# A change to a kernel

A Trainium2 kernel in raw Bass. Each change is traced through the code before it is run; then its result is given, and at the end why.

## The inputs

The reference program's inputs, by name, type and shape:

~~~text
x: float32 [2, 2048, 512]
itok_B_0_7: int32 [2]
condB_tauraws: float32 [2]
cond_256: float32 [2, 128]
condB_bn2: float32 [2]
cond_1024: float32 [2, 512]
L0_cond_weight: float32 [8, 512, 512]
L0_cond_bias: float32 [8, 512]
L1_cond_tau_ctx: float32 []
L1_cond_Wg: float32 [512, 1024]
L1_cond_bg: float32 [512]
L1_cond_Wn1: float32 [128, 512]
L1_cond_bn1: float32 [128]
L1_cond_Wsoma: float32 [512, 512]
L1_cond_bsoma: float32 [512]
L1_cond_Wtemp: float32 [512, 512]
L1_cond_btemp: float32 [512]
L1_cond_Wout: float32 [512, 512]
L1_cond_gamma: float32 [512]
L1_cond_beta: float32 [512]
~~~

## The kernel

This version passes the check below. Parts that the changes do not touch are left out, as marked.

~~~python
from contextlib import ExitStack
import concourse.bass as bass
from concourse import mybir
P = 128
E = 512
KT = E // P
N = 512
D = 2
BATCH = 2
SEQ = 2048
TPB = SEQ // N
TILES = BATCH * TPB
HI, LO = 0, 1
# ... lines 14 to 18 left out
CTX_ORDER = (2, 3, 0, 1)
# ... lines 20 to 23 left out
V_BG, V_BSOMA, V_BTEMP, V_BN1, V_BLEND = 0, 4, 8, 12, 13
V_COLS = 21
S_COLS = 1 + D
def build(nc, x_t, ids, w_subj, b_subj, w_g, w_n1, w_n2, w_soma, w_temp, w_out, vecs, scal, bn_2, gamma, beta, out):
    mod_dram = nc.dram_tensor("mod_rows", (D * N,), F32).ap()
    out_v = out.rearrange("b (t j p) e -> (b t) j p e", p=P, j=KT)
    with ExitStack() as ctx:
        def sb(name, shape, dt=F32):
            return ctx.enter_context(nc.sbuf_tensor(name, shape, dt))
        def sem(name):
            return ctx.enter_context(nc.semaphore(name))
        wl0 = sb("wl0", [P, KT, 2, E], F32R)
        wg = sb("wg", [P, 2 * KT, 2, E], F32R)
        wn1 = sb("wn1", [P, 1, 2, E], F32R)
        wn2 = sb("wn2", [P, 2, P], F32R)
        wsoma = sb("wsoma", [P, KT, 2, E], F32R)
# ... lines 40 to 42 left out
        ys = sb("ys", [P, KT, 2, N], F32R)
        cts = sb("cts", [P, KT + 2, 2, N], F32R)
        h1s = sb("h1s", [P, 2, N], F32R)
        xraw = sb("xraw", [P, KT, N])
        y = sb("y", [P, KT, N])
        soma = sb("soma", [P, KT, N])
        res = sb("res", [P, KT, E])
        th = sb("th", [P, 2, N])
        tr0 = sb("tr0", [P, 2, N])
        tr1 = sb("tr1", [P, N])
        h1 = sb("h1", [P, N])
        mod_row = sb("mod_row", [D, N])
# ... lines 55 to 59 left out
        vec = sb("vec", [P, V_COLS])
        half_b = sb("half_b", [P, V_BN1])
        bsubj = sb("bsubj", [P, BATCH, KT])
# ... lines 63 to 67 left out
        half_bn2 = sb("half_bn2", [D, 1])
# ... lines 69 to 73 left out
        blend = sb("blend", [P, D, KT])
# ... lines 75 to 77 left out
        tr_last = sb("tr_last", [P, D, KT])
# ... lines 79 to 82 left out
        idt = sb("idt", [1, BATCH], mybir.dt.int32)
        psA = ctx.enter_context(nc.psum_tensor("psA", [P, KT, N], F32))
        psB = ctx.enter_context(nc.psum_tensor("psB", [P, KT, N], F32))
        ids_in, small_in, bsubj_in, affine_in = (sem(f"{n}_in") for n in ("ids", "small", "bsubj", "affine"))
        x0_in = [sem(f"x0_in{c}") for c in range(KT)]
        x_in = sem("x_in")
        w1_in = sem("w1_in")
# ... lines 90 to 95 stand in the diff
        w1_hi, w1_lo = sem("w1_hi"), sem("w1_lo")
        n2_hi, n2_done = sem("n2_hi"), sem("n2_done")
        setup = sem("setup")
        mh_done = sem("mh_done")
        exp_ready, exp_done = sem("exp_ready"), sem("exp_done")
        xh, xl = sem("xh"), sem("xl")
# ... lines 102 to 108 stand in the diff
        mod_sent, mod_done = sem("mod_sent"), sem("mod_done")
        soma_done = sem("soma_done")
        g_th, gated = sem("g_th"), sem("gated")
        trace = sem("trace")
        blended, bl_hi, bl_lo = sem("blended"), sem("bl_hi"), sem("bl_lo")
        t_th, sg_raw, sg_hi, sg_lo = sem("t_th"), sem("sg_raw"), sem("sg_hi"), sem("sg_lo")
        turned, res_in, res_beta = sem("turned"), sem("res_in"), sem("res_beta")
        ln_stats, ln_mv, ln_centred, ln_eps, ln_rstd, result = (
            sem(f"ln_{n}") for n in ("stats", "mv", "centred", "eps", "rstd", "result"))
        def need(eng, semaphore, count):
            if not (isinstance(count, int) and count <= 0):
                eng.wait_ge(semaphore, count)
        def bits(ap):
            return ap.bitcast(F32)
        slices = ([("subj", k, wl0[:, k], 1.0) for k in range(KT)]
                  + [(w_n1, 0, wn1[:, 0], 1.0)]
                  + [(w_soma, k, wsoma[:, k], 1.0) for k in range(KT)]
                  + [(w_g, k, wg[:, k], 1.0) for k in range(2 * KT)]
                  + [(w_temp, k, wtemp[:, k], 1.0) for k in range(KT)]
                  + [(w_out, k, wout[:, k], 0.5) for k in range(KT)])
# ... lines 129 to 134 stand in the diff
        RES_DMAS = KT // PAIR * QUADS
        def tr_slot(c):
            return KT + c if c < 2 else c - 2
        @block.sync
        def _(sp):
            sp.dma_start(idt[:], ids).then_inc(ids_in, 16)
            def load_x0(c):
# ... lines 142 to 159 stand in the diff
                sp.wait_ge(xl, n * KT)
                sp.dma_start(xraw[:], x_t[bass.ds(n, 1)].rearrange("a p k t -> p (a k) t")).then_inc(x_in, 16)
            def store(n):
                for j in range(KT):
                    sp.wait_ge(result, n * KT + j + 1)
                    sp.dma_start(out_v[bass.ds(n, 1), j].rearrange("a p e -> p (a e)"), res[:, j]).then_inc(stored, 16)
            def spread_mod(n):
                need(sp, mod_two, n + 1)
                sp.dma_start(mod_dram.rearrange("(d n) -> d n", d=D), mod_row[:]).then_inc(mod_sent, 16)
                need(sp, mod_sent, (n + 1) * 16)
                need(sp, blended, n * KT)
                sp.dma_start(mod[:].rearrange("p d n -> p (d n)"), mod_dram.partition_broadcast(P)).then_inc(mod_done, 16)
            def residual(n):
                for i in range(KT // PAIR):
                    need(sp, turned, n * KT + (i + 1) * PAIR)
# ... lines 175 to 183 stand in the diff
                spread_mod(n + 1)
                residual(n + 1)
            sp.wait_ge(xl, 4 * KT)
            sp.dma_start(xraw[:], w_subj[bass.ds(sid[1], 1)].rearrange("s k p e -> p (s k) e")).then_inc(w1_in, 16)
            store(2)
            spread_mod(3)
            sp.wait_ge(w1_lo, KT)
            load_x(4)
            residual(3)
            load_x(5)
# ... lines 194 to 196 left out
            with sp.Fori(4, 6) as n:
                load_x(n + 2)
# ... lines 199 to 205 left out
            sp.wait_ge(stored, TILES * KT * 16)
        @block.tensor
        def _(pe):
            def split_mm(dst, w, a, start, stop):
                pe.matmul(dst, w[HI], a[HI], start=start, stop=False)
                pe.matmul(dst, w[HI], a[LO], start=False, stop=False)
                return pe.matmul(dst, w[LO], a[HI], start=False, stop=stop)
            def cols(w, k, o):
                return [w[:, k, h, o * P:(o + 1) * P] for h in (HI, LO)]
            def pair(a, k):
                return [a[:, k, h] for h in (HI, LO)]
            def weights(count):
                pe.wait_ge(w_lo, count)
            def first_subject_layer():
                for k in range(KT - 1):
                    pe.wait_ge(w_hi, AT_L0 + k + 1)
                    pe.wait_ge(xl, k + 1)
                    for o in range(KT):
                        pe.matmul(psB[:, o], cols(wl0, k, o)[HI], xs_sgs[:, k, HI], start=k == 0, stop=False)
                        pe.matmul(psB[:, o], cols(wl0, k, o)[HI], xs_sgs[:, k, LO], start=False, stop=False)
                    weights(AT_L0 + k + 1)
                    for o in range(KT):
                        pe.matmul(psB[:, o], cols(wl0, k, o)[LO], xs_sgs[:, k, HI], start=False, stop=False)
                weights(AT_L0 + KT)
                pe.wait_ge(xl, KT)
                for o in range(KT):
                    split_mm(psB[:, o], cols(wl0, KT - 1, o), pair(xs_sgs, KT - 1), False, True).then_inc(l0_mm, 1)
            def subject_layer(n):
                need(pe, soma_done, n * KT)
                for k in range(KT):
                    need(pe, xl, n * KT + k + 1)
                    for o in range(KT):
                        if k == 0 and o == 2:
                            need(pe, mod_th, n)
# ... lines 240 to 281 stand in the diff
                        weights(AT_TEMP + k + 1)
                    need(pe, bl_lo, n * KT + k + 1)
                    for o in range(KT):
                        if k == 0:
                            need(pe, g_th, n * KT + o + 1)
                        m = split_mm(psA[:, o], cols(wtemp, k, o), pair(cts, tr_slot(k)), k == 0, k == KT - 1)
                        if k == KT - 1:
                            m.then_inc(t_mm, 1)
            def output_layer(n, early):
                def with_high(k, j):
                    a = xs_sgs[:, k, HI, j * P:(j + 1) * P]
                    pe.matmul(psA[:, j], a, wout[:, k, HI], start=k == 0, stop=False)
                    pe.matmul(psA[:, j], a, wout[:, k, LO], start=False, stop=False)
                def with_low(k, j):
                    return pe.matmul(psA[:, j], xs_sgs[:, k, LO, j * P:(j + 1) * P], wout[:, k, HI],
                                     start=False, stop=k == KT - 1)
                for k, row_tiles in enumerate(early):
# ... lines 299 to 307 left out
                for j in range(KT):
                    for k in range(KT):
                        if k >= len(early) or j not in early[k]:
                            with_high(k, j)
# ... lines 312 to 318 stand in the diff
                    subject_layer(n + 1)
                temporal_layer(n, first)
                if not last:
                    hidden(n + 1)
                if first:
                    weights(END)
                output_layer(n, early=(range(KT), range(2) if last else range(KT)))
                if not last:
                    modulation(n + 1)
                    soma_layer(n + 1)
            pe.wait_ge(ident_done, 1)
            for _ in range(WARM_UPS):
# ... lines 331 to 340 stand in the diff
            step(3, boundary=True)
            with pe.Fori(4, TILES - 1) as n:
                step(n)
            step(TILES - 1, last=True)
        @block.scalar
        def _(act):
            act.dma_start(vec[:], vecs).then_inc(small_in, 16)
            act.dma_start(sca[:], scal.partition_broadcast(P)).then_inc(small_in, 16)
# ... lines 349 to 360 stand in the diff
                for c in range(KT):
                    act.activation(xs_sgs[:, c, HI], xraw[:, c], ACT.Copy).then_inc(xh, 1)
            def high_y0():
# ... lines 364 to 369 stand in the diff
                for o in range(KT):
                    need(act, l0_mm, n * KT + o + 1)
                    act.activation(y[:, o], psB[:, o], ACT.Identity, bias=bsubj[:, b, o:o + 1])
                    act.activation(ys[:, o, HI], psB[:, o], ACT.Identity, bias=bsubj[:, b, o:o + 1]).then_inc(y_hi, 1)
            def split_ctx(n, some):
                for i in some:
                    need(act, ctx_raw, n * KT + i + 1)
                    if i == 0:
                        need(act, g_mm, n * KT)
                    if i == 2:
# ... lines 380 to 401 stand in the diff
                    need(act, t_mm, n * KT)
# ... lines 403 to 408 stand in the diff
                    need(act, g_mm, n * KT + o + 1)
                    if o >= 2:
                        need(act, blended, n * KT + o - 1)
                    act.activation(th[:, o % 2], psA[:, o], ACT.Tanh, bias=half_b[:, V_BG + o:V_BG + o + 1], scale=0.5)\
                       .then_inc(g_th, 1)
                    if o >= 1:
                        split_blend(n, o - 1)
                    if o == 1 and late_x is not None:
                        split_x(late_x)
                split_blend(n, KT - 1)
            def temporal_gates(n):
                def gate(i):
                    need(act, t_mm, n * KT + i + 1)
                    if i < 2:
                        need(act, blended, n * KT + i + 3)
                    else:
                        need(act, res_in, (n + 1) * RES_DMAS * 16)
                    act.activation(gate_slots[i], psA[:, i], ACT.Tanh,
                                   bias=half_b[:, V_BTEMP + i:V_BTEMP + i + 1], scale=0.5).then_inc(t_th, 1)
                def high(i):
                    need(act, sg_raw, n * KT + i + 1)
                    act.activation(xs_sgs[:, i, HI], gate_slots[i], ACT.Copy).then_inc(sg_hi, 1)
                gate(0)
                gate(1)
                high(0)
                gate(2)
                gate(3)
# ... lines 436 to 441 stand in the diff
                        act.wait_ge(diag_done, KT + k + 1)
                        if k == 0:
                            need(act, l0_mm, n * KT + KT)
                        act.activation(wl0[:, k, HI], xraw[:, k], ACT.Copy).then_inc(w1_hi, 1)
                    gates(n, late_x=n + 1)
                else:
                    if not last:
                        split_x(n + 1)
                    gates(n)
                if not last:
                    make_y(n + 1, b_next)
                    split_ctx(n + 1, (0, 1))
                temporal_gates(n)
                if not last:
                    hidden(n + 1)
                    split_ctx(n + 1, (2, 3))
                    modulation(n + 1)
                    soma_act(n + 1)
            def high_x0(k):
                act.wait_ge(x0_in[k], 16)
                act.activation(xs_sgs[:, k, HI], xraw[:, k], ACT.Copy).then_inc(xh, 1)
            high_x0(0)
            for k in range(KT):
                split_weight(k)
                if k + 1 < KT:
                    high_x0(k + 1)
                if k == KT - 2:
                    act.wait_ge(exp_ready, 1)
                    act.activation(exps[:], sca[:], ACT.Exp).then_inc(exp_done, 1)
                    act.activation(bexp[:], bexp[:], ACT.Exp).then_inc(exp_done, 1)
                    act.activation(unused[:], sca[:, 0:1], ACT.Gelu)
            for i in range(AT_N1, AT_SOMA + 3):
                split_weight(i)
# ... lines 475 to 501 stand in the diff
            with act.Fori(4, TILES - 1) as n:
                step(n, 1)
            step(TILES - 1, 1, last=True)
        @block.gpsimd
        def _(pool):
            def add_beta(n):
                need(pool, sg_lo, n * KT + KT)
                need(pool, res_in, (n + 1) * RES_DMAS * 16)
                for j in range(KT):
                    pool.tensor_tensor(res[:, j], res[:, j], beta_b[:], ALU.add).then_inc(res_beta, 1)
            def inv_std(n):
                need(pool, result, n * KT)
                for j in range(KT):
                    need(pool, ln_mv, n * KT + j + 1)
                    pool.tensor_tensor(veps[:, j:j + 1], mv[:, j, 1:2], eps[:], ALU.add).then_inc(ln_eps, 1)
                    need(pool, ln_eps, n * KT + j + 1)
                    pool.tensor_tensor(rstd[:, j:j + 1], veps[:, j:j + 1], minus_half[:], ALU.pow).then_inc(ln_rstd, 1)
            pool.memset(ident[:], 0.0).then_inc(ident_zero, 1)
            pool.wait_ge(ident_zero, 1)
            pool.affine_select(out=ident[:], in_=ident[:], compare_op=ALU.not_equal, fill=1.0, base=0,
                               pattern=[[-1, P]], channel_multiplier=1).then_inc(ident_done, 1)
# ... lines 523 to 531 stand in the diff
                inv_std(n)
            step(0)
            with pool.Fori(1, TILES) as n:
                step(n)
        @block.vector
        def _(dve):
            def stt(dst, a, s, b, op0, op1):
                return dve.scalar_tensor_tensor(out=dst, in0=a, scalar=s, in1=b, op0=op0, op1=op1)
            def minus(dst, a, hi):
                return dve.tensor_tensor(dst, a, bits(hi), ALU.subtract)
            links = [0]
            const = sem("const")
# ... lines 544 to 547 left out
            def small_constants():
# ... lines 549 to 557 left out
                dve.tensor_scalar(half_bn2[:], bn2[:], 0.5, None, ALU.mult)
                dve.tensor_scalar(half_b[:], vec[:, 0:V_BN1], 0.5, None, ALU.mult).then_inc(setup, 1)
            def decays_and_blend():
                link(dve.tensor_copy(w2wide[:, 0:D], w2raw[:]))
                dve.tensor_copy(wn2[:, HI], w2wide[:]).then_inc(n2_hi, 1)
                dve.wait_ge(n2_hi, 1)
                minus(wn2[:, LO], w2wide[:], wn2[:, HI]).then_inc(n2_done, 1)
                dve.wait_ge(exp_done, 2)
                link(dve.tensor_scalar(exps[:], exps[:], 1.0, None, ALU.add))
                link(dve.reciprocal(decay[:], exps[:]))
                link(dve.tensor_tensor(bsum[:], bexp[:, 0], bexp[:, 1], ALU.add))
                link(dve.reciprocal(bsum[:], bsum[:]))
                for d in range(D):
                    link(stt(blend[:, d], bexp[:, d], 0.25, bsum[:], ALU.mult, ALU.mult))
            def add_identity(buf, k):
                block_k = buf[:, k * P:(k + 1) * P]
# ... lines 574 to 584 stand in the diff
                    minus(xs_sgs[:, c, LO], xraw[:, c], xs_sgs[:, c, HI]).then_inc(xl, 1)
            def y_low(n):
                for o in range(KT):
                    need(dve, y_hi, n * KT + o + 1)
                    minus(ys[:, o, LO], y[:, o], ys[:, o, HI]).then_inc(y_lo, 1)
            def low_y0():
                for o in range(KT):
                    dve.wait_ge(y_hi, o + 1)
                    stt(ys[:, o, LO], psB[:, o], bsubj[:, 0, o:o + 1], bits(ys[:, o, HI]), ALU.add, ALU.subtract)\
                        .then_inc(y_lo, 1)
            def context(n, some):
                if 0 in some:
                    need(dve, ctx_kept, n * KT)
                    need(dve, bl_lo, n * KT)
                else:
                    need(dve, ctx_lo, n * KT + 2)
                for i in some:
                    c = CTX_ORDER[i]
                    dve.tensor_tensor_scan(tr0[:, c % 2], decay[:, 0:1].to_broadcast([P, N]), y[:, c],
                                           ctx_last[:, c:c + 1], ALU.mult, ALU.add).then_inc(ctx_raw, 1)
                for i in some:
                    c = CTX_ORDER[i]
                    need(dve, ctx_raw, n * KT + i + 1)
                    dve.tensor_copy(ctx_last[:, c:c + 1], tr0[:, c % 2, N - 1:N]).then_inc(ctx_kept, 1)
                    need(dve, ctx_hi, n * KT + i + 1)
                    minus(cts[:, c, LO], tr0[:, c % 2], cts[:, c, HI]).then_inc(ctx_lo, 1)
            def hidden(n):
                need(dve, h1_hi, n + 1)
                minus(h1s[:, LO], h1[:], h1s[:, HI]).then_inc(h1_lo, 1)
            def modulation(n):
                need(dve, mod_th, n + 1)
                dve.tensor_scalar(mod_row[:], mod_row[:], 2.0, None, ALU.add).then_inc(mod_two, 1)
            def blend_low(n, c):
                need(dve, bl_hi, n * KT + c + 1)
                minus(cts[:, tr_slot(c), LO], tr0[:, c % 2], cts[:, tr_slot(c), HI]).then_inc(bl_lo, 1)
            def turn(n, i):
                if i == 0:
                    need(dve, stored, n * KT * 16)
                else:
                    need(dve, res_in, n * RES_DMAS * 16 + i * QUADS * 16)
                for j in range(PAIR):
# ... lines 626 to 632 stand in the diff
                need(dve, blended, n * KT)
                need(dve, ctx_lo, n * KT + KT)
                for c in range(KT):
                    s = c % 2
                    base = n * KT * STEPS + c * STEPS
                    need(dve, g_th, n * KT + c + 1)
                    if c >= 1:
                        need(dve, blended, n * KT + c)
                    stt(th[:, s], th[:, s], 1.0, y[:, c], ALU.add, ALU.mult).then_inc(gated, 1)
                    need(dve, gated, n * KT + c + 1)
                    if c >= 2:
                        need(dve, bl_lo, n * KT + c - 1)
                    stt(tr0[:, s], th[:, s], blend[:, 0, c:c + 1], mod[:, 0], ALU.mult, ALU.mult).then_inc(trace, 1)
                    stt(tr1[:], th[:, s], blend[:, 1, c:c + 1], mod[:, 1], ALU.mult, ALU.mult).then_inc(trace, 1)
                    if c >= 1:
                        blend_low(n, c - 1)
                    for d, buf in enumerate((tr0[:, s], tr1[:])):
                        dve.wait_ge(trace, base + d + 1)
                        dve.tensor_tensor_scan(buf, decay[:, 1 + d:2 + d].to_broadcast([P, N]), buf,
                                               tr_last[:, d, c:c + 1], ALU.mult, ALU.add).then_inc(trace, 1)
                    for d, buf in enumerate((tr0[:, s], tr1[:])):
                        dve.wait_ge(trace, base + D + d + 1)
                        dve.tensor_copy(tr_last[:, d, c:c + 1], buf[:, N - 1:N]).then_inc(trace, 1)
                    dve.wait_ge(trace, base + D + D + 1)
# ... lines 657 to 662 stand in the diff
            def soma_gate(n):
                need(dve, soma_done, n * KT + KT)
                for c in range(KT + 1):
                    if c < KT:
                        need(dve, t_th, n * KT + c + 1)
                        stt(gate_slots[c], gate_slots[c], 1.0, soma[:, c], ALU.add, ALU.mult).then_inc(sg_raw, 1)
                    if c >= 1:
                        need(dve, sg_hi, n * KT + c)
                        minus(xs_sgs[:, c - 1, LO], gate_slots[c - 1], xs_sgs[:, c - 1, HI]).then_inc(sg_lo, 1)
            def norm(n, last=False):
                def stats_of(j):
                    need(dve, o_mm, n * KT + j + 1)
                    dve.bn_stats(stats[:, j], psA[:, j]).then_inc(ln_stats, 1)
                def aggregate(j):
                    dve.bn_aggr(mv[:, j], stats[:, j]).then_inc(ln_mv, 1)
                def centre(j):
                    need(dve, ln_mv, n * KT + j + 1)
                    stt(normed[:, j % 2], psA[:, j], mv[:, j, 0:1], gamma_b[:], ALU.subtract, ALU.mult)\
                        .then_inc(ln_centred, 1)
# ... lines 682 to 717 left out
                finish(3)
            def second_weights_low():
                for k in range(KT):
                    dve.wait_ge(w1_hi, k + 1)
# ... lines 722 to 734 stand in the diff
                soma_gate(n)
                if not last:
                    hidden(n + 1)
                    context(n + 1, (2, 3))
                norm(n, last)
                if not last:
                    modulation(n + 1)
            dve.wait_ge(ident_done, 1)
            for k in range(KT):
                dve.wait_ge(stage_in[k], 16)
                add_identity(stage[k], k)
                x_low(0, (k,))
                split_weight(k)
                if k == 1:
                    small_constants()
            for i in range(AT_N1, AT_SOMA + 3):
                split_weight(i)
            dve.wait_ge(bsubj_in, 16 * BATCH)
            low_y0()
            split_weight(AT_SOMA + 3)
            split_weight(AT_G)
            decays_and_blend()
# ... lines 757 to 772 stand in the diff
            for k in range(KT):
                add_identity(xraw[:, k], k)
            step(3, boundary=True)
            dve.wait_ge(trace, TPB * KT * 6)
            link(dve.memset(tr_last[:], 0.0))
            with dve.Fori(4, TILES - 1) as n:
                step(n)
            step(TILES - 1, last=True)
def kernel(x, itok_B_0_7, condB_tauraws, cond_256, condB_bn2, cond_1024, L0_cond_weight, L0_cond_bias,
# ... lines 782 to 786 left out
    def tiled(a, axis):
        a = np.moveaxis(np.asarray(a), axis, -1)
        a = a.reshape(*a.shape[:-1], -1, QUADS, KT, QP).swapaxes(-3, -2).reshape(a.shape)
# ... lines 790 to 795 left out
    subj = tiled(tiled(L0_cond_weight, 1), 2)
    arrays = {
        "x_t": np.ascontiguousarray(tiled(x, 2).reshape(TILES, N, KT, P).transpose(0, 3, 2, 1)),
        "ids": np.asarray(itok_B_0_7).reshape(1, BATCH),
        "w_subj": np.ascontiguousarray(subj.transpose(0, 2, 1).reshape(subj.shape[0], KT, P, E)),
        "b_subj": np.ascontiguousarray(tiled(L0_cond_bias, 1).reshape(-1, KT, P).transpose(0, 2, 1)),
# ... lines 802 to 822 left out
~~~

## The check

Each version is built for the chip and then run in the instruction-level simulator with its race detector on. The run must end, and the outputs must be finite and agree with the reference within bounds. A version can fail by a data race, a semaphore race, a deadlock, NaN or inf, wrong values, a read of memory that it has not written, or a refusal by the build. The simulator fills memory that was never written with NaN and refuses most reads of bytes that still belong to an earlier tile.

## Change 1, to the kernel above

~~~diff
--- before.py
+++ after.py
@@ -90,6 +90,7 @@
         stored = sem("stored")
         SLOTS = 8
         stage_in = [sem(f"stage_in{s}") for s in range(SLOTS)]
+        late_in = [sem(f"late_in{k}") for k in range(KT)]
         ident_zero, ident_done = sem("ident_zero"), sem("ident_done")
         diag_done = sem("diag_done")
         w_hi, w_lo = sem("w_hi"), sem("w_lo")
@@ -102,7 +103,7 @@
         l0_mm, g_mm, t_mm, s_mm, o_mm = (sem(f"{n}_mm") for n in ("l0", "g", "t", "s", "o"))
         n1_mm, mod_mm = sem("n1_mm"), sem("mod_mm")
         y_hi, y_lo = sem("y_hi"), sem("y_lo")
-        y0_sum = sem("y0_sum")
+        y0_full = sem("y0_full")
         ctx_raw, ctx_hi, ctx_lo, ctx_kept = (sem(f"ctx_{n}") for n in ("raw", "hi", "lo", "kept"))
         h1_hi, h1_lo = sem("h1_hi"), sem("h1_lo")
         mod_th, mod_two = sem("mod_th"), sem("mod_two")
@@ -129,6 +130,13 @@
         AT_L0, AT_N1, AT_SOMA, AT_G, AT_TEMP, AT_OUT = 0, 4, 5, 9, 17, 21
         END = len(slices)
         stage = [res[:, 0], res[:, 1], res[:, 2], res[:, 3], th[:, 0], th[:, 1], normed[:, 0], normed[:, 1]]
+        def staged(i):
+            if i < AT_TEMP:
+                return stage[i % SLOTS], stage_in[i % SLOTS], 16 * (i // SLOTS + 1)
+            if i < AT_OUT:
+                s = (i - AT_TEMP + 1) % KT
+                return stage[s], stage_in[s], 64 if s == 0 else 48
+            return xraw[:, i - AT_OUT], late_in[i - AT_OUT], 16
         block = ctx.enter_context(nc.Block())
         gate_slots = [th[:, 0], th[:, 1], normed[:, 0], normed[:, 1]]
         turning = normed[:].rearrange("p i e -> p (i e)").rearrange("p (b i c) -> p b i c", b=P // QP, i=PAIR)
@@ -142,18 +150,30 @@
                 sp.dma_start(xraw[:, c], x_t[0, :, c]).then_inc(x0_in[c], 16)
             load_x0(0)
             sp.wait_ge(ids_in, 16)
-            sid = [sp.value_load(idt[0:1, b:b + 1], min_val=0, max_val=w_subj.shape[0] - 1) for b in range(BATCH)]
-            for i, (src, k, _, _) in enumerate(slices):
+            sid = [sp.value_load(idt[0:1, 0:1], min_val=0, max_val=w_subj.shape[0] - 1)]
+            def load_weight(i):
+                src, k, _, _ = slices[i]
+                rows_k = w_subj[bass.ds(sid[0], 1), k].rearrange("s p e -> p (s e)") if src == "subj" else src[k]
+                buf, landed, _ = staged(i)
+                sp.dma_start(buf, rows_k).then_inc(landed, 16)
+            for k in range(KT):
+                load_weight(k)
+                if k + 1 < KT:
+                    load_x0(k + 1)
+            load_weight(AT_N1)
+            sid.append(sp.value_load(idt[0:1, 1:2], min_val=0, max_val=w_subj.shape[0] - 1))
+            for b in range(BATCH):
+                sp.dma_start(bsubj[:, b], b_subj[bass.ds(sid[b], 1)].rearrange("s p k -> p (s k)"))\
+                  .then_inc(bsubj_in, 16)
+            for i in range(AT_SOMA, AT_TEMP):
                 if i >= SLOTS:
                     sp.wait_ge(w_lo, i - SLOTS + 1)
-                rows_k = w_subj[bass.ds(sid[0], 1), k].rearrange("s p e -> p (s e)") if src == "subj" else src[k]
-                sp.dma_start(stage[i % SLOTS], rows_k).then_inc(stage_in[i % SLOTS], 16)
-                if i + 1 < KT:
-                    load_x0(i + 1)
-                if i == AT_N1:
-                    for b in range(BATCH):
-                        sp.dma_start(bsubj[:, b], b_subj[bass.ds(sid[b], 1)].rearrange("s p k -> p (s k)"))\
-                          .then_inc(bsubj_in, 16)
+                load_weight(i)
+            sp.wait_ge(xl, KT)
+            sp.dma_start(xraw[:], x_t[1]).then_inc(x_in, 16)
+            for i in range(AT_TEMP, AT_OUT):
+                sp.wait_ge(w_lo, AT_TEMP if i == AT_OUT - 1 else i - SLOTS + 1)
+                load_weight(i)
             sp.dma_start(gamma_b[:], gamma.partition_broadcast(P)).then_inc(affine_in, 16)
             sp.dma_start(beta_b[:], beta.partition_broadcast(P)).then_inc(affine_in, 16)
             def load_x(n):
@@ -175,9 +195,12 @@
                     for q in range(QUADS):
                         sp.dma_start(res[:, i * PAIR:(i + 1) * PAIR, q * P:(q + 1) * P],
                                      turning[q * QP:(q + 1) * QP]).then_inc(res_in, 16)
-            load_x(1)
             spread_mod(0)
+            sp.wait_ge(xl, 2 * KT)
+            for i in range(AT_OUT, END):
+                load_weight(i)
             residual(0)
+            sp.wait_ge(w_lo, END)
             with sp.Fori(0, 2) as n:
                 load_x(n + 2)
                 store(n)
@@ -240,42 +263,63 @@
                         m = split_mm(psB[:, o], cols(wl0, k, o), pair(xs_sgs, k), k == 0, k == KT - 1)
                         if k == KT - 1:
                             m.then_inc(l0_mm, 1)
-            def hidden(n):
+            def hidden(n, bank=psB[:, 0]):
                 for k in range(KT):
                     need(pe, y_lo, n * KT + k + 1)
-                    m = split_mm(psB[:, 0], [wn1[:, 0, h, k * P:(k + 1) * P] for h in (HI, LO)], pair(ys, k),
+                    m = split_mm(bank, [wn1[:, 0, h, k * P:(k + 1) * P] for h in (HI, LO)], pair(ys, k),
                                  k == 0, k == KT - 1)
                 m.then_inc(n1_mm, 1)
-            def modulation(n):
+            def modulation(n, bank=psB[:, 2]):
                 need(pe, h1_lo, n + 1)
-                split_mm(psB[:, 2], [wn2[:, h] for h in (HI, LO)], [h1s[:, h] for h in (HI, LO)],
+                split_mm(bank, [wn2[:, h] for h in (HI, LO)], [h1s[:, h] for h in (HI, LO)],
                          True, True).then_inc(mod_mm, 1)
-            def soma_layer(n, first=False):
+            def soma_layer(n):
                 for o in range(KT):
                     if o == 1:
                         need(pe, h1_hi, n + 1)
                     if o >= 2:
                         need(pe, soma_done, n * KT + o - 1)
                     for k in range(KT):
-                        if first and o == 0:
-                            weights(AT_SOMA + k + 1)
                         m = split_mm(psB[:, 1 - o % 2], cols(wsoma, k, o), pair(ys, k), k == 0, k == KT - 1)
                     m.then_inc(s_mm, 1)
-            def gate_layer(n, first=False):
-                for o in range(KT):
+            def first_soma_layer():
+                for o in range(KT):
+                    pe.wait_ge(y0_full, o + 1)
+                    for k in range(KT):
+                        if o == 0:
+                            weights(AT_SOMA + k + 1)
+                        m = split_mm(psB[:, o], cols(wsoma, k, o), pair(ys, k), k == 0, k == KT - 1)
+                    m.then_inc(s_mm, 1)
+                    if o == 1:
+                        pe.wait_ge(n2_done, 1)
+                        modulation(0, psA[:, 2])
+            def gate_of_y(o):
+                for k in range(KT):
+                    split_mm(psA[:, o], cols(wg, k, o), pair(ys, k), k == 0, False)
+            def gate_of_ctx(n, o):
+                for i, k in enumerate(CTX_ORDER):
                     if o == 0:
-                        need(pe, ln_centred, n * KT)
-                    for k in range(KT):
-                        if first and o == 0:
-                            weights(AT_G + k + 1)
-                        split_mm(psA[:, o], cols(wg, k, o), pair(ys, k), k == 0, False)
-                    for i, k in enumerate(CTX_ORDER):
-                        if o == 0:
-                            need(pe, ctx_lo, n * KT + i + 1)
-                            if first:
-                                weights(AT_G + 2 * KT)
-                        m = split_mm(psA[:, o], cols(wg, KT + k, o), pair(cts, k), False, i == KT - 1)
-                    m.then_inc(g_mm, 1)
+                        need(pe, ctx_lo, n * KT + i + 1)
+                    m = split_mm(psA[:, o], cols(wg, KT + k, o), pair(cts, k), False, i == KT - 1)
+                m.then_inc(g_mm, 1)
+            def gate_layer(n):
+                need(pe, ln_centred, n * KT)
+                for o in range(KT):
+                    gate_of_y(o)
+                    gate_of_ctx(n, o)
+            def first_gate_layer():
+                weights(AT_G + KT)
+                gate_of_y(0)
+                gate_of_y(1)
+                weights(AT_G + 2 * KT)
+                gate_of_ctx(0, 0)
+                gate_of_ctx(0, 1)
+                pe.wait_ge(mod_th, 1)
+                gate_of_y(2)
+                gate_of_ctx(0, 2)
+                pe.wait_ge(h1_hi, 1)
+                gate_of_y(3)
+                gate_of_ctx(0, 3)
             def temporal_layer(n, first=False):
                 for k in range(KT):
                     if first:
@@ -312,7 +356,10 @@
                             m = with_low(k, j)
                     m.then_inc(o_mm, 1)
             def step(n, first=False, last=False, boundary=False):
-                gate_layer(n, first)
+                if first:
+                    first_gate_layer()
+                else:
+                    gate_layer(n)
                 if boundary:
                     pe.wait_ge(w1_lo, KT)
                 if not last:
@@ -331,10 +378,8 @@
                 pe.matmul(psA[:, 0, 0:P], ident[:], ident[:], start=True, stop=True)
             first_subject_layer()
             weights(AT_N1 + 1)
-            hidden(0)
-            soma_layer(0, first=True)
-            pe.wait_ge(n2_done, 1)
-            modulation(0)
+            hidden(0, psA[:, 3])
+            first_soma_layer()
             step(0, first=True)
             with pe.Fori(1, 3) as n:
                 step(n)
@@ -349,12 +394,13 @@
             act.dma_start(w2raw[:], w_n2).then_inc(small_in, 16)
             act.dma_start(bn2[:], bn_2).then_inc(small_in, 16)
             def split_weight(i):
+                buf, landed, count = staged(i)
                 if i < KT:
                     act.wait_ge(diag_done, i + 1)
                 else:
-                    act.wait_ge(stage_in[i % SLOTS], 16 * (i // SLOTS + 1))
+                    act.wait_ge(landed, count)
                 _, _, dst, scale = slices[i]
-                act.activation(dst[:, HI], stage[i % SLOTS], ACT.Copy, scale=scale).then_inc(w_hi, 1)
+                act.activation(dst[:, HI], buf, ACT.Copy, scale=scale).then_inc(w_hi, 1)
             def split_x(n):
                 need(act, x_in, n * 16)
                 need(act, o_mm, (n - 1) * KT)
@@ -364,6 +410,10 @@
                 for o in range(KT):
                     act.wait_ge(l0_mm, o + 1)
                     act.activation(ys[:, o, HI], psB[:, o], ACT.Identity, bias=bsubj[:, 0, o:o + 1]).then_inc(y_hi, 1)
+            def full_y0():
+                for o in range(KT):
+                    act.wait_ge(y_lo, o + 1)
+                    act.activation(y[:, o], psB[:, o], ACT.Identity, bias=bsubj[:, 0, o:o + 1]).then_inc(y0_full, 1)
             def make_y(n, b):
                 need(act, gated, n * KT)
                 need(act, turned, n * KT)
@@ -380,22 +430,26 @@
                         need(act, t_mm, n * KT)
                     c = CTX_ORDER[i]
                     act.activation(cts[:, c, HI], tr0[:, c % 2], ACT.Copy).then_inc(ctx_hi, 1)
-            def hidden(n):
+            def hidden(n, bank=psB[:, 0]):
                 need(act, n1_mm, n + 1)
                 need(act, h1_lo, n)
                 need(act, mod_mm, n)
-                act.activation(h1[:], psB[:, 0], ACT.Gelu, bias=vec[:, V_BN1:V_BN1 + 1])
-                act.activation(h1s[:, HI], psB[:, 0], ACT.Gelu, bias=vec[:, V_BN1:V_BN1 + 1]).then_inc(h1_hi, 1)
-            def modulation(n):
+                act.activation(h1[:], bank, ACT.Gelu, bias=vec[:, V_BN1:V_BN1 + 1])
+                act.activation(h1s[:, HI], bank, ACT.Gelu, bias=vec[:, V_BN1:V_BN1 + 1]).then_inc(h1_hi, 1)
+            def modulation(n, bank=psB[:, 2]):
                 need(act, mod_done, n * 16)
                 need(act, mod_mm, n + 1)
-                act.activation(mod_row[:], psB[0:D, 2], ACT.Tanh, bias=half_bn2[:], scale=0.5).then_inc(mod_th, 1)
-            def soma_act(n, some=range(KT)):
+                act.activation(mod_row[:], bank[0:D], ACT.Tanh, bias=half_bn2[:], scale=0.5).then_inc(mod_th, 1)
+            def soma_act(n):
                 need(act, sg_raw, n * KT)
-                for o in some:
+                for o in range(KT):
                     need(act, s_mm, n * KT + o + 1)
                     act.activation(soma[:, o], psB[:, 1 - o % 2], ACT.Gelu, bias=vec[:, V_BSOMA + o:V_BSOMA + o + 1])\
                        .then_inc(soma_done, 1)
+            def first_soma_act(o):
+                act.wait_ge(s_mm, o + 1)
+                act.activation(soma[:, o], psB[:, o], ACT.Gelu, bias=vec[:, V_BSOMA + o:V_BSOMA + o + 1])\
+                   .then_inc(soma_done, 1)
             def split_blend(n, c):
                 need(act, blended, n * KT + c + 1)
                 if c == 0:
@@ -403,6 +457,19 @@
                 if c == 2:
                     need(act, g_mm, n * KT + KT)
                 act.activation(cts[:, tr_slot(c), HI], tr0[:, c % 2], ACT.Copy).then_inc(bl_hi, 1)
+            def first_gates():
+                act.wait_ge(w_lo, AT_TEMP)
+                for o in range(KT):
+                    act.wait_ge(g_mm, o + 1)
+                    if o >= 2:
+                        act.wait_ge(blended, o - 1)
+                    act.activation(th[:, o % 2], psA[:, o], ACT.Tanh, bias=half_b[:, V_BG + o:V_BG + o + 1], scale=0.5)\
+                       .then_inc(g_th, 1)
+                    if o >= 1:
+                        split_blend(0, o - 1)
+                    if o >= 2:
+                        split_weight(AT_OUT + 2 * (o - 2))
+                        split_weight(AT_OUT + 2 * (o - 2) + 1)
             def gates(n, late_x=None):
                 need(act, sg_lo, n * KT)
                 for o in range(KT):
@@ -436,6 +503,16 @@
                 high(1)
                 high(2)
                 high(3)
+            def first_step():
+                first_gates()
+                make_y(1, 0)
+                split_blend(0, KT - 1)
+                split_ctx(1, (0, 1))
+                temporal_gates(0)
+                hidden(1)
+                split_ctx(1, (2, 3))
+                modulation(1)
+                soma_act(1)
             def step(n, b_next, last=False, boundary=False):
                 if boundary:
                     for k in range(KT):
@@ -475,27 +552,28 @@
             act.wait_ge(bsubj_in, 16 * BATCH)
             high_y0()
             split_weight(AT_SOMA + 3)
+            full_y0()
             split_weight(AT_G)
-            hidden(0)
+            hidden(0, psA[:, 3])
             for i in (1, 2):
                 split_weight(AT_G + i)
-            soma_act(0, (0,))
+            first_soma_act(0)
             for i in (3, 4):
                 split_weight(AT_G + i)
-            soma_act(0, (1,))
+            first_soma_act(1)
+            split_weight(AT_G + 5)
             split_ctx(0, (0, 1))
-            split_weight(AT_G + 5)
-            soma_act(0, (2,))
+            act.wait_ge(setup, 1)
+            modulation(0, psA[:, 2])
             split_weight(AT_G + 6)
-            soma_act(0, (3,))
+            first_soma_act(2)
             split_weight(AT_G + 7)
-            act.wait_ge(setup, 1)
-            modulation(0)
+            first_soma_act(3)
             split_ctx(0, (2, 3))
-            for i in range(AT_TEMP, END):
+            split_x(1)
+            for i in range(AT_TEMP, AT_OUT):
                 split_weight(i)
-            act.wait_ge(w_lo, END)
-            step(0, 0)
+            first_step()
             with act.Fori(1, 3) as n:
                 step(n, 0)
             step(3, 1, boundary=True)
@@ -523,9 +601,6 @@
             pool.memset(eps[:], EPS)
             pool.memset(minus_half[:], -0.5).then_inc(mh_done, 1)
             pool.wait_ge(mh_done, 1)
-            for o in range(KT):
-                pool.wait_ge(y_lo, o + 1)
-                pool.tensor_tensor(y[:, o], bits(ys[:, o, HI]), bits(ys[:, o, LO]), ALU.add).then_inc(y0_sum, 1)
             pool.wait_ge(affine_in, 32)
             def step(n):
                 add_beta(n)
@@ -574,11 +649,12 @@
                 dve.tensor_tensor(block_k, block_k, ident[:], ALU.add).then_inc(diag_done, 1)
             def split_weight(i):
                 _, _, dst, scale = slices[i]
+                buf, _, _ = staged(i)
                 dve.wait_ge(w_hi, i + 1)
                 if scale == 1.0:
-                    minus(dst[:, LO], stage[i % SLOTS], dst[:, HI]).then_inc(w_lo, 1)
+                    minus(dst[:, LO], buf, dst[:, HI]).then_inc(w_lo, 1)
                 else:
-                    stt(dst[:, LO], stage[i % SLOTS], scale, bits(dst[:, HI]), ALU.mult, ALU.subtract).then_inc(w_lo, 1)
+                    stt(dst[:, LO], buf, scale, bits(dst[:, HI]), ALU.mult, ALU.subtract).then_inc(w_lo, 1)
             def x_low(n, some=range(KT)):
                 for c in some:
                     need(dve, xh, n * KT + c + 1)
@@ -626,7 +702,7 @@
                     rows_j = y[:, :, (i * PAIR + j) * P:(i * PAIR + j + 1) * P]
                     dve.transpose(turning[:, :, j].rearrange("p b (k f) -> p b k f", k=KT),
                                   rows_j.rearrange("p k (t b) -> p b k t", b=P // QP)).then_inc(turned, 1)
-            def traces(n, boundary=False):
+            def traces(n, first=False, boundary=False):
                 STEPS = 6
                 need(dve, mod_done, (n + 1) * 16)
                 need(dve, trace, n * KT * STEPS)
@@ -657,6 +733,8 @@
                     dve.tensor_tensor(tr0[:, s], tr0[:, s], tr1[:], ALU.add).then_inc(blended, 1)
                     if boundary and c == 1:
                         x_low(n + 1)
+                    if first and c == 0:
+                        turn(n, 0)
                     if c == 1:
                         turn(n, 1)
                 blend_low(n, KT - 1)
@@ -722,13 +800,24 @@
                     minus(wl0[:, k, LO], xraw[:, k], wl0[:, k, HI]).then_inc(w1_lo, 1)
                 dve.wait_ge(ctx_kept, TPB * KT)
                 link(dve.memset(ctx_last[:], 0.0))
+            def first_step():
+                traces(0, first=True)
+                y_low(1)
+                for i in range(AT_OUT, END):
+                    split_weight(i)
+                soma_gate(0)
+                hidden(1)
+                context(1, (0, 1))
+                context(1, (2, 3))
+                norm(0)
+                modulation(1)
             def step(n, last=False, boundary=False):
                 if boundary:
                     second_weights_low()
                 elif not last:
                     x_low(n + 1)
                 turn(n, 0)
-                traces(n, boundary)
+                traces(n, boundary=boundary)
                 if not last:
                     y_low(n + 1)
                     context(n + 1, (0, 1))
@@ -757,16 +846,17 @@
             hidden(0)
             for i in range(1, 5):
                 split_weight(AT_G + i)
-            dve.wait_ge(y0_sum, KT)
+            dve.wait_ge(y0_full, KT)
             context(0, (0, 1))
-            for i in range(5, 8):
+            split_weight(AT_G + 5)
+            modulation(0)
+            for i in range(6, 8):
                 split_weight(AT_G + i)
-            modulation(0)
             context(0, (2, 3))
-            for i in range(AT_TEMP, END):
+            x_low(1)
+            for i in range(AT_TEMP, AT_OUT):
                 split_weight(i)
-            dve.wait_ge(w_lo, END)
-            step(0)
+            first_step()
             with dve.Fori(1, 3) as n:
                 step(n)
             dve.wait_ge(w1_in, 16)
~~~

### Trace

1. The diff, in order.
 - Semaphores: adds `late_in[k]`; `y0_sum` becomes `y0_full`.
 - `staged(i)`: slices 17 to 20 go to `res` slots, 21 to 24 to `xraw`.
 - SP: prologue loads reordered; `x_t[1]` loaded early; output weights loaded into `xraw` after `spread_mod(0)`.
 - PE: banks become parameters; `first_soma_layer` uses `psB[:, o]`; `first_gate_layer` interleaves y and context parts on `psA`.
 - ACT: `split_weight` uses `staged`; new `full_y0`, `first_soma_act`, `first_gates`, `first_step`; prologue reordered.
 - Pool: the y sum is removed.
 - DVE: `split_weight` uses `staged`; `traces` gains `first`; new `first_step`; prologue reordered; the `w_lo` END wait is removed.

2. Are the slot counts of `staged` right? Slot 0 takes slices 0, 8, 16, then 20, so its fourth load brings 64. Slot 1 takes 1, 9, then 17: 48; slots 2 and 3 likewise. Slice 17 waits `w_lo >= 10`, which is slice 9 finished; slice 20 waits `w_lo >= 17`, which is slice 16. Both engines split in index order 0 to 24, so these counts name the right slices. Closed.

3. Is `xraw` overwritten early? `x_t[1]` waits `xl >= 4`; DVE's `x_low` raises `xl` after ACT's `xh`, so both readers are done. The output weights wait `xl >= 8`, raised by `x_low(1)`. `load_x(2)` stands behind `sp.wait_ge(w_lo, END)`. Closed.

4. Who now writes `y` for tile 0? ACT's `full_y0` writes `y[:, o]` from `psB[:, o]` after `y_lo >= o + 1`. DVE waits `y0_full` at KT before `context`. High, low and full reads of one bank are chained by `y_hi` and `y_lo`, so ACT and DVE never hold the same bank at once. PE's `first_soma_layer` waits `y0_full >= o + 1` before writing that bank. Closed.

5. Do the `psA` banks collide? `hidden(0, psA[:, 3])` is read by ACT before `h1_hi`, and PE waits `h1_hi >= 1` before `gate_of_y(3)`. `modulation(0, psA[:, 2])` is read before `mod_th`, and PE waits `mod_th >= 1` before `gate_of_y(2)`. Each gate group owns a 2 KiB bank (512 fp32), so the start flag, which by the Trainium skill's PSUM page clears the bits of a whole bank, cannot disturb another group. The tile 0 soma reads of `psB` end by `soma_done` 4, which `subject_layer(1)` waits for at its start. Closed.

6. Does the prologue run through? ACT splits to slice 14, then `split_ctx(0, (0, 1))` needs `ctx_raw` 1 and 2. DVE reaches `context(0, (0, 1))` after slice 13 and `y0_full` 4, both already given by ACT. ACT's `modulation(0)` needs `mod_mm` 1, which PE issues after soma column 1, `n2_done` and `h1_lo`. DVE's `modulation(0)` follows slice 14. `context(0, (2, 3))` on DVE follows slice 16, which ACT splits before its `split_ctx(0, (2, 3))`. `split_x(1)` needs `x_in` 16, given by SP after `xl` 4. After the prologue `ctx_raw` is 4 and `t_th` is 0.

7. Does `first_gates` against `traces(0, first=True)` run through? ACT at o = 0 and 1 raises `g_th` to 2, and `split_blend(0, 0)` needs `blended` 1. DVE at c = 0 gives it, then does `turn(0, 0)`. SP has run `spread_mod(0)`, loaded the four late weights and then `residual(0)`, so `turn(0, 1)` at c = 1 gets `res_in` 64. At o = 2 ACT gets `blended` 1 and 2 and `late_in`; at o = 3 `blended` 2 and 3. DVE at c = 3 needs `g_th` 4 and, for `blend_low(0, 2)`, `bl_hi` 3; both come before ACT's `make_y(1, 0)`. `make_y` needs `gated` 4, `turned` 4 and `l0_mm` up to 8, and PE's `subject_layer(1)` needs only finished things. `split_blend(0, 3)` gets `blended` 4, and DVE's last `blend_low` ends. Closed up to here.

8. What does ACT meet next? `first_step` reads `split_blend(0, KT - 1)`, `split_ctx(1, (0, 1))`, `temporal_gates(0)`. With n = 1 and i = 0, `need(act, ctx_raw, n * KT + i + 1)` is a wait for 5. Only `context` on DVE increments `ctx_raw`, and it stands at 4.

9. Where does DVE issue `context(1, (0, 1))`? Its `first_step` is `traces(0, first=True)`, `y_low(1)`, the four output splits, `soma_gate(0)`, `hidden(1)`, then `context(1, (0, 1))`. `y_low(1)` needs `y_hi` 8, which `make_y(1)` gives; the splits need `w_hi` 25, which `first_gates` gave. `soma_gate(0)` at c = 0 has `need(dve, t_th, n * KT + c + 1)`, a wait for 1.

10. Can `t_th` reach 1 otherwise? Its only increment is in `temporal_gates`, on ACT, which stands behind the wait of step 8. ACT waits for `ctx_raw` 5 from a DVE instruction behind `soma_gate(0)`; DVE waits for `t_th` 1 from an ACT instruction behind `split_ctx(1, (0, 1))`. The Trainium skill gives each engine its own instruction stream, so neither can step past its wait. The regular `step` differs: there DVE runs `context(n + 1, (0, 1))` straight after `y_low(n + 1)` and before `soma_gate(n)`, matching ACT. DVE's `hidden(1)`, needing `h1_hi` 2 from after `temporal_gates(0)`, is a second wait in front of the same context, so the cycle holds twice.

11. Is another fault met earlier? `turn(0, 0)` writes `normed`, last read as slots for slices 14 and 15, many waited DVE steps before. `residual(0)` writes `res` after `turned`, behind DVE's splits of 17 to 20. `first_gates` guards `th` with `w_lo >= AT_TEMP`. These close, and no operand is illegal for its engine.

12. The cycle of ACT and DVE in the first step does not depend on timing and is met on every schedule, before tile 0 is normalised. The forecast is a hang, with ACT at `ctx_raw` 5 and DVE at `t_th` 1.

Verdict before the run: it deadlocks (chance of passing: 3 in 100).

### Result

The version deadlocked.

~~~text
DeadlockException: Deadlock detected!
simulate(): machine quiescent with 14 timeline(s) still parked — deadlock:
  Core 0: ACT waits for DVE, DVE waits for ACT.
  The program has branches, so an instruction said to be still to come may never run.
  Core 0: ACT is stuck at I-2343 (EventSemaphore, just before kernel.py:432): ctx_raw (Sem148) is 4 and must be >= 5. DVE I-3106 (TensorScalarPtr, kernel.py:679) would add 1, but comes 10 instructions after I-3087, where DVE is stuck; 15 more instructions would add to it.
  Core 0: DVE is stuck at I-3087 (TensorScalarPtr, kernel.py:614):
~~~

## Trying a fix

Steps 8 to 10 found it. ACT's I-2343 is the wait with `ctx_raw` 4 below 5; DVE's I-3106, ten instructions after the stuck I-3087, is the missing scan. DVE's own semaphore is cut off; step 9 gives `t_th` 1. The first context half must precede `soma_gate(0)`.

~~~diff
--- before.py
+++ after.py
@@ -806,7 +806,7 @@
                 for i in range(AT_OUT, END):
                     split_weight(i)
+                context(1, (0, 1))
                 soma_gate(0)
                 hidden(1)
-                context(1, (0, 1))
                 context(1, (2, 3))
                 norm(0)
~~~

The first context half now needs only `ctx_kept` 4, `bl_lo` 4 and ACT's `ctx_hi` 5 and 6, which need nothing from `soma_gate(0)`. The second half stays behind `hidden(1)`, matching ACT. No count or buffer changes. The remaining risk is a race or a wait, hidden so far, in the rest of tile 0 or at the entry to the regular loop, where left-out lines matter; the printed counts agree there, so passing is likely. Chance of passing: 87 in 100.

The patched version passed the check.

The run confirms that the cycle is gone and that the version passes, though it was not run on a chip. The patch cures the fault, but gives up a line of the change: the soma gate no longer precedes the first two context scans; it still precedes the other two. Directly after `y_low(1)` would also break the cycle. "needs only" is false: the half also waits for `ctx_raw` 5 and 6, from its own scans.

## Why change 1 failed

The deciding rule, that each engine has its own instruction stream and synchronizes through semaphores, is the Trainium skill's. Before the change, tile 0 used the regular DVE `step`, whose `context(n + 1, (0, 1))` stands before `soma_gate(n)`; that protected ACT's order of split before gate.

A chip would hang too: the skill's hang page lists unsatisfiable semaphore waits as a cause (not run).

The trace in hindsight. Steps 8 to 10 decided it, and they hold. DVE's wait for `t_th` 1 agrees with the code, but the message ends before naming it. Step 10's further wait, `h1_hi` 2 in DVE's `hidden(1)`, stood in front of the same context. The patch answers it too, since the first context half now precedes `hidden(1)`.

Step 7's `res_in` 64 rests on `QUADS` being 4, whose definition is left out; DVE's stop just ahead of I-3106 is consistent with it. The lines behind the closings of steps 2 to 5 stand unchanged in the patched version, which passes.

To carry over. When a change reorders work on one engine, list in program order the waits and increments of that engine and of each engine it waits for or signals, and check that no wait depends, directly or through other engines, on an increment queued behind a wait that depends on it in turn.
